# A change to a kernel

A Trainium2 kernel in raw Bass. Each change is traced through the code before it is run; then its result is given, and at the end why.

## The inputs

The reference program's inputs, by name, type and shape:

~~~text
x: float32 [4, 1024, 256]
ctx_1024: float32 [4, 64, 256]
g_xattn: float32 [1]
g_ffn: float32 [1]
L0_xattn_Wq: float32 [256, 256]
L0_xattn_Wk: float32 [256, 256]
L0_xattn_Wv: float32 [256, 256]
L0_xattn_gru_wih: float32 [768, 256]
L0_xattn_gru_whh: float32 [768, 256]
L0_xattn_gru_bih: float32 [768]
L0_xattn_gru_bhh: float32 [768]
L0_xattn_slot_norm_w: float32 [256]
L0_xattn_input_norm_w: float32 [256]
L0_ffn_gate_w: float32 [16, 256]
L0_ffn_up_w: float32 [16, 1024, 256]
L0_ffn_up_b: float32 [16, 1024]
L0_ffn_gw: float32 [16, 1024, 256]
L0_ffn_gb: float32 [16, 1024]
L0_ffn_down_w: float32 [16, 256, 1024]
L0_ffn_down_b: float32 [16, 256]
L0_ffn_sh_gate_w: float32 [512, 256]
L0_ffn_sh_up_w: float32 [512, 256]
L0_ffn_sh_down_w: float32 [256, 512]
~~~

## The kernel

This version passes the check below. Parts that the changes do not touch are left out, as marked.

~~~python
import concourse.bass as bass
from concourse import mybir
from contextlib import ExitStack
F32 = mybir.dt.float32
F32R = mybir.dt.float32r
F16 = mybir.dt.float16
I32 = mybir.dt.int32
U32 = mybir.dt.uint32
ALU = mybir.AluOpType
ACT = mybir.ActivationFunctionType
AX = mybir.AxisListType.X
P = 128
# ... lines 13 to 33 left out
def flamingo_kernel(nc, x, ctx_tok, tanh_in, wq, wk_t, wv_t, wih_t, whh_t, vectors, gate_t,
                    w_expert, gate_b, up_b, down_b, w_shared, out):
    T, D = x.shape
    M = ctx_tok.shape[0]
    B = 4
    MB = M // B
    KC = D // P
    G = T // GROUP
    PAIRS = B // 2
    GPP = G // PAIRS
    ITERS = 3
    SCALE = float(D) ** -0.5
    RMS_EPS, LN_EPS, ATTN_EPS = 1e-6, 1e-5, 1e-6
    assert KC == 2 and MB == 64 and T // B == 2 * GROUP and GPP == 4
    NB = GPP * BLK
    LOW = 32
    NR = LOW + NB
    NT = GPP * BLK
    E = gate_t.shape[1]
    CAP = -(-T // E) * 2
    WCOL = 6 * P
    FS = w_shared.shape[1]
# ... lines 56 to 71 left out
    assert G * E == P and CAP == AW * BW and E % BLK == 0 and FS == BLK == 4
    with ExitStack() as whole:
# ... lines 74 to 78 left out
        class Region:
            def __init__(self, start, end):
                self.at, self.end = START + start, START + end
            def __call__(self, name, shape, dt=F32):
                size = 2 if dt == F16 else 4
# ... lines 84 to 95 left out
        O = 544
# ... lines 97 to 99 left out
        vw_hi = att("vw_hi", [P, PAIRS, 2, 3 * D], F32R)
# ... lines 101 to 106 left out
        vw_lo = att("vw_lo", [P, PAIRS, 2, 3 * D], F32R)
# ... lines 108 to 123 left out
        attn = loop("attn", [P, PAIRS, 2, 2 * GROUP], F32R)
# ... lines 125 to 144 left out
        same_e = before_end("same_e", [P, P])
        before = before_end("before", [P, P])
# ... lines 147 to 151 left out
        sh_lo = sh_place("sh_lo", [P, FS, WCOL], F32R)
        sh_full = Region(O + 123904, O + 148480)("sh_full", [P, FS, WCOL])
        sh_hi = sh_place("sh_hi", [P, FS, WCOL], F32R)
        work = Region(O + 181248, O + 197632)("work", [P, 8, GROUP])
        small_place = Region(O + 208896, O + 212096)
        stats2 = small_place("stats2", [P, G * BLK, 6])
        mv2 = small_place("mv2", [P, G * BLK, 2])
        var2 = small_place("var2", [P, G * BLK])
        rstd2 = small_place("rstd2", [P, G * BLK])
        shift2 = small_place("shift2", [P, G * BLK])
# ... lines 162 to 169 stand in the diff
        four_i = small_place("four_i", [P, BW, BLK], I32)
        own_e = small_place("own_e", [P, BW, BLK])
        tok_i = small_place("tok_i", [P, NW], I32)
        tok_f = small_place("tok_f", [P, NW])
        idx_all = small_place("idx_all", [P, E, BLK], U32)
        idx_in = small_place("idx_in", [P, BLK], U32)
        idx_out = small_place("idx_out", [P, BLK], U32)
        weight = small_place("weight", [P, BLK, 1])
        after_gru = Region(O + 105472, O + 123904)
        hid_hi = after_gru("hid_hi", [P, FS, GROUP], F32R)
# ... lines 180 to 185 stand in the diff
        silu = after_state("silu", [P, 2, GROUP])
        hid = after_state("hid", [P, 2, GROUP])
        after_attn = Region(O + 197632, O + 208896)
        got = after_attn("got", [P, BLK, ROW])
        y = after_attn("y", [P, BLK, D])
# ... lines 191 to 197 left out
        lists = Region(O + 32768, O + 32768 + GPP * GROUP * 4)
        hi_f = lists("hi_f", [P, GROUP], F16)
        lo_f = lists("lo_f", [P, GROUP], F16)
        tok_h = lists("tok_h", [P, NW, E], F16)
# ... lines 202 to 219 left out
        def sum_squares(pe, run, pair, g4, wait_read=None):
# ... lines 221 to 223 left out
            for blk in range(BLK):
                col = (pair * GPP + g4) * BLK + blk
# ... lines 226 to 237 left out
        G1 = GPP
# ... lines 239 to 253 left out
        with ExitStack() as setup:
# ... lines 255 to 270 left out
            vw_f = first("vw_f", [P, PAIRS, 3 * D])
# ... lines 272 to 300 left out
            C_PICK = 12 + 2 * GPP + 4
# ... lines 302 to 317 left out
            def _(act):
# ... lines 319 to 348 left out
                for n in range(2 * PAIRS):
# ... lines 350 to 352 left out
                act.wait_ge(e_w, 3 + 2 * PAIRS)
# ... lines 354 to 363 left out
            def _(pool):
# ... lines 365 to 382 left out
                for j in (*range(GPP), *range(LOW // BLK, LOW // BLK + GPP)):
# ... lines 384 to 410 left out
            def _(pe):
# ... lines 412 to 434 left out
                for n in range(2 * PAIRS):
# ... lines 436 to 500 left out
        with ExitStack() as main:
# ... lines 502 to 506 left out
            small = side[:, 0, :]
            logit = side[:, 1, :]
            egate, eup, edown, exps = wide[:, 0:2, :], wide[:, 2:4, :], down, side
            m_r, m_z, m_h, m_x = (sem(f"m_{n}") for n in "rzhx")
            a_r, a_z, a_h, a_n = (sem(f"a_{n}") for n in "rzhn")
            v_q = sem("v_q")
            v_pre, v_mix, v_new = (sem(f"v_{n}") for n in ("pre", "mix", "new"))
# ... lines 514 to 518 left out
            m_score, m_rms, m_csum = sem("m_score"), sem("m_rms"), sem("m_csum")
# ... lines 520 to 525 left out
            d_attn = [sem(f"d_attn{h}") for h in range(2)]
            DMA_ATTN = 2 * 2 * 16
# ... lines 528 to 535 left out
            UNITS = 2 * G
            def tokens(pair, g4):
                g = pair * GPP + g4
                return slice(g * GROUP, (g + 1) * GROUP)
            LAST = ITERS - 1
            RUN_UNITS = ITERS * UNITS
            TURN = LAST * UNITS + 2 * GPP
# ... lines 543 to 565 left out
            def digits(part, n):
                return part.bitcast(F16).rearrange("p (w q n e) -> p (w q) n e", q=QS, n=n, e=BLK)
# ... lines 568 to 570 left out
            hot_a1 = slots[:, :, 0:HOT_K].bitcast(F16).rearrange("p k (w n e) -> p k w n e", n=AW, e=BLK)
            hot_b0 = digits(flat_raw[:, 0:HOT_B], BW)
            hot_b1 = (digits(flat_raw[:, HOT_B:HOT_B + HOT_B // 2], BW), digits(flat_got[:, 0:HOT_B // 2], BW))
            assert HOT_B * 3 // 2 <= HALF_F * WCOL and HOT_B // 2 <= BLK * ROW and HOT_K <= GPP * GROUP
            l_sh, l_gw = sem("l_sh"), sem("l_gw")
# ... lines 576 to 578 left out
            p2 = sem("p2")
            t_tok, t_h = sem("t_tok"), sem("t_h")
            v2 = sem("v2")
            v_x1, v_st, v_ln, a_norm, v_norm = (
                sem(n) for n in ("v_x1", "v_st", "v_ln", "a_norm", "v_norm"))
            a_hh, m_sub, a_hlo, v_hlo = sem("a_hh"), sem("m_sub"), sem("a_hlo"), sem("v_hlo")
            p_gw, p_sh, a_sh, p_neg, p_bit = (sem(n) for n in ("p_gw", "p_sh", "a_sh", "p_neg", "p_bit"))
# ... lines 586 to 589 left out
            v_tot, m_tot, v_slot, t_slot = sem("v_tot"), sem("m_tot"), sem("v_slot"), sem("t_slot")
# ... lines 591 to 601 left out
            def x_part(g, k):
                if g < GPP:
# ... lines 604 to 610 left out
                return (a_hlo, g + 1) if g < G - 1 else (v_hlo, 1)
            CHAINS = ((0, 1, 2), (3, 4), (5,), (6,), (7,))
            CHAIN_OF = (0, 0, 0, 1, 1, 2, 3, 4)
            def gate_bank(f):
                return wide[:, f % 2 * 2, :]
# ... lines 616 to 622 stand in the diff
            @block.sync
            def _(sp):
                for g in range(G1, G):
                    sp.dma_start(x_tile(g), xv[g]).then_inc(l_x1[g - G1], 16)
                def move_attention(s, pair, h):
                    half = slice(h * GROUP, (h + 1) * GROUP)
                    sp.wait_ge(v_alo, 2 * s + h + 1)
                    for b in range(2):
                        sp.dma_start(attn[rows_of(b), pair, b, half].bitcast(F32), rms_c[rows_of(b), h, :]).then_inc(d_attn[h], 16)
                        sp.dma_start(attn[rows_of(1 - b), pair, b, half].bitcast(F32), expo[rows_of(b), half]).then_inc(d_attn[h], 16)
                def load_x(g):
                    if g < GPP:
                        sp.wait_ge(m_x, LAST * UNITS + 2 * (g + 1))
                    elif g < GPP + 2:
                        sp.wait_ge(m_x, TURN)
                    else:
                        sp.wait_ge(v_x1, g - 1)
                    for k in range(KC):
                        sp.dma_start(x_part(g, k), xv[g][:, :, k * P:(k + 1) * P]).then_inc(l_xg[g], 16)
                def store_x1(g):
                    sp.wait_ge(v_x1, g + 1)
                    for k in range(KC):
                        sp.dma_start(orows[g][:, :, k * P:(k + 1) * P],
                                     slots[:, k, group_of(g)].rearrange("p (b q) -> p b q", q=P)).then_inc(w_x1, 16)
                with sp.Fori(0, LAST) as it:
                    for pair in range(PAIRS):
                        for h in range(2):
# ... lines 650 to 656 stand in the diff
                load_x(GPP - 1)
                for h in range(2):
                    sp.wait_ge(d_attn[h], DMA_ATTN * PAIRS * ITERS)
                def store_h(g):
                    if g < G - 1:
                        sp.wait_ge(a_norm, g + 1)
# ... lines 663 to 669 stand in the diff
                for g in range(3):
                    store_x1(g)
                store_h(0)
                store_x1(3)
                store_h(1)
                load_x(6)
# ... lines 676 to 678 left out
                load_x(7)
# ... lines 680 to 684 left out
                sp.wait_ge(v_new, ITERS * G + 1)
# ... lines 686 to 715 left out
            def _(pool):
# ... lines 717 to 729 left out
                with pool.Fori(0, ITERS - 1) as it:
# ... lines 731 to 737 left out
                        add_squares(pool, g)
                        pool.wait_ge(s_hi, run + 1)
                        nc.gpsimd.tensor_tensor(slots_lo[:, :, sl], slots[:, :, sl], slots_hi[:, :, sl].bitcast(F32),
                                                ALU.subtract).then_inc(s_lo, 1)
                def iota_select(dst, src, op, fill, base):
# ... lines 743 to 748 stand in the diff
                pool.wait_ge(m_x, TURN)
                pool.wait_ge(v_alo, 2 * PAIRS * ITERS)
                nc.gpsimd.memset(gw_hi[:, :, :].bitcast(F32), 0.0).then_inc(p2, 1)
                nc.gpsimd.memset(gw_lo[:, :, :].bitcast(F32), 0.0).then_inc(p2, 1)
                nc.gpsimd.memset(same_e[:, :], 0.0).then_inc(p2, 1)
                nc.gpsimd.memset(neg_f[:, :], 0.0).then_inc(p_neg, 1)
                for u in range(32):
                    nc.gpsimd.memset(bit_f[:, u:u + 1], float(1 << (29 - u)) if u < 30 else 0.0)
                    last = nc.gpsimd.memset(bit_i[:, u:u + 1], 1 << (28 - u) if u < 29 else 0)
                last.then_inc(p_bit, 1)
                pool.wait_ge(p_neg, 1)
                nc.gpsimd.affine_select(out=neg_f[:, :], in_=neg_f[:, :], compare_op=ALU.not_equal, fill=-1.0,
# ... lines 761 to 768 stand in the diff
                pool.wait_ge(p_gw, 1)
                nc.gpsimd.tensor_tensor(gw_lo[:, :, P - E:P], gw_f[:, :, :], gw_hi[:, :, P - E:P].bitcast(F32),
                                        ALU.subtract).then_inc(p_gw, 1)
                for n in range(1 - G, G):
                    pool.wait_ge(p2, 3 + n + G - 1)
                    iota_select(same_e, same_e, ALU.not_equal, 1.0, -E * n)
                pool.wait_ge(p2, 3 + 2 * G - 1)
                iota_select(before, same_e, ALU.is_ge, 0.0, -1)
                nc.gpsimd.iota(part_i[:, :], pattern=[[0, 1]], base=0, channel_multiplier=1).then_inc(p2, 1)
                nc.gpsimd.iota(four_i[:, :, :], pattern=[[0, BW], [1, BLK]], base=0, channel_multiplier=0).then_inc(p2, 1)
                nc.gpsimd.iota(tok_i[:, :], pattern=[[P, BLK], [GROUP, G]], base=-HALF_T,
# ... lines 780 to 790 stand in the diff
                for i in range(2):
                    pool.wait_ge(w_rows[i], 16 * G // 2)
                nc.gpsimd.tensor_copy(idx_in[:, :], idx_all[:, 0, :]).then_inc(p_idx, 1)
                pool.wait_ge(p_idx, 1)
# ... lines 795 to 800 stand in the diff
                        .then_inc(p_idx, 1)
                    pool.wait_ge(p_idx, e + 1)
                    pool.sem_inc(p_step, 1)
                    for j in range(BLK):
                        pool.indirect_dma_start(got[:, j, :], None, rows,
# ... lines 806 to 832 left out
            def _(pe):
                def gru_unit(it, pair, g4, c, between=None):
                    u = it * UNITS + (pair * GPP + g4) * 2 + c
# ... lines 836 to 838 left out
                    if c == 0:
                        pe.wait_ge(s_hi, it * G + pair * GPP + g4 + 1)
                        pe.wait_ge(s_lo, it * G + pair * GPP + g4 + 1)
# ... lines 842 to 855 left out
                    def wait_attention():
                        pe.wait_ge(d_attn[g4 % 2], DMA_ATTN * (2 * it + pair + 1))
                    pe.wait_ge(a_r, u + 1)
                    from_slots(gate_r, c, False)
                    if c == 0 and g4 == 0:
                        pe.wait_ge(a_z, u + 1)
# ... lines 862 to 867 left out
                    else:
# ... lines 869 to 871 left out
                        pe.wait_ge(a_z, u + 1)
# ... lines 873 to 878 left out
                    pe.wait_ge(v_pre, u + 1)
                    from_attention(gate_x, 4 + c, True).then_inc(m_x, 1)
                def scores(s, pair, split_before, first=False):
                    if not first:
                        pe.wait_ge(v_attn, 2 * s)
                    for h in range(2):
                        for part in (s_hi, s_lo):
                            pe.wait_ge(part, split_before + GPP - 1 + h)
# ... lines 887 to 894 left out
                        last.then_inc(m_score, 1)
# ... lines 896 to 919 left out
                def half_iteration(it, pair, softmax, more):
                    s = 2 * it + pair + 1
                    turn = softmax and not more
                    first_run = G * it + GPP * pair + G
                    gru_unit(it, pair, 0, 0)
                    gru_unit(it, pair, 0, 1)
                    if softmax:
                        sum_squares(pe, first_run - 1, 1 - pair, GPP - 1, (v_ms, s))
                        scores(s, 1 - pair, first_run - GPP)
                        turn_rms(s)
                    gru_unit(it, pair, 1, 0, (lambda: spread_rms(s, 0)) if softmax else None)
                    if softmax:
                        spread_rms(s, 1)
                    gru_unit(it, pair, 1, 1)
                    if more:
                        sum_squares(pe, first_run, pair, 0, (v_ms, s + 1))
                    if turn:
                        turn_slots(0, (v_mul, 2 * s + 2))
                    gru_unit(it, pair, 2, 0, (lambda: column_sums(s)) if softmax else None)
                    if softmax:
                        turn_rec(s)
                    def spread_after_slots():
                        if turn:
                            pe.wait_ge(v_x1, 1)
                        spread_rec(s)
                    gru_unit(it, pair, 2, 1, spread_after_slots if softmax else None)
                    if more:
                        sum_squares(pe, first_run + 1, pair, 1, (v_ms, s + 1))
                    if turn:
                        turn_slots(1, (v_attn, 2 * s + 2))
                    gru_unit(it, pair, 3, 0)
                    gru_unit(it, pair, 3, 1, (lambda: turn_slots(2, (v_dia2, s + 1))) if turn else None)
# ... lines 952 to 964 left out
                def turn_slots(g, *free):
                    pe.wait_ge(v_new, LAST * G + g + 2)
                    for wait in free:
                        pe.wait_ge(*wait)
                    for k in range(KC):
                        last = turn_block(g, k)
                    last.then_inc(t_tok, 1)
# ... lines 972 to 985 left out
                with pe.Fori(0, ITERS - 1) as it:
                    half_iteration(it, 0, True, True)
                    half_iteration(it, 1, True, True)
                half_iteration(ITERS - 1, 0, True, False)
                def turn_h(g, *free):
                    if g < G - 1:
                        pe.wait_ge(a_norm, g + 1)
                    else:
                        pe.wait_ge(v_norm, 1)
                    for wait in free:
                        pe.wait_ge(*wait)
                    for b in range(BLK):
                        for k in range(KC):
                            last = nc.tensor.matmul(h_banks(g)[:, k, b * P:(b + 1) * P], hg[:, g % 2, b, k * P:(k + 1) * P],
                                                    ident[:, :], start=(b == 0), stop=(b == BLK - 1), is_transpose=True,
                                                    skip_group_check=True)
                    last.then_inc(t_h, 1)
                def router(g):
                    pe.wait_ge(*h_low_done(g))
                    sl = group_of(g)
                    c0 = P - E - g * E
                    n = 0
                    for k in range(KC):
                        for w, h in ((gw_hi, slots_hi), (gw_hi, slots_lo), (gw_lo, slots_hi)):
                            n += 1
                            last = nc.tensor.matmul(logit[:, :], w[:, k, c0:c0 + P], h[:, k, sl],
                                                    start=(g == 0 and n == 1), stop=(g == G - 1 and n == 3 * KC))
                    return last
                def into_hidden(n, g, f, between=None):
                    sl = bass.ds(g * GROUP, GROUP)
                    for bank, s_m, s_v, c in ((gate_bank(f), m_g, a_silu, 0), (up_bank(f), m_u, v_hid, 2)):
                        pe.wait_ge(s_v, n + 1)
                        m = 0
                        for k in range(KC):
                            if c == 2 and k == 1 and between is not None:
                                between()
                            cols = slice((c + k) * P, (c + k + 1) * P)
                            for w, h in ((sh_hi, slots_hi), (sh_hi, slots_lo), (sh_lo, slots_hi)):
                                m += 1
                                last = nc.tensor.matmul(bank, w[:, f, cols], h[:, k, sl],
                                                        start=(m == 1), stop=(m == 3 * KC))
                        last.then_inc(s_m, 1)
                def out_of_hidden(n, g, f):
# ... lines 1029 to 1031 left out
                    for b in range(BLK):
                        tok = slice(b * P, (b + 1) * P)
                        for m, (h, w) in enumerate(((hid_hi, sh_hi), (hid_lo, sh_hi), (hid_hi, sh_lo))):
                            last = nc.tensor.matmul(down[:, b // 2, (b % 2) * D:(b % 2 + 1) * D], h[:, f, tok],
                                                    w[:, f, 4 * P:6 * P], start=(f == 0 and m == 0 and b % 2 == 0),
                                                    stop=(f == FS - 1 and m == 2), skip_group_check=True)
                    last.then_inc(m_dn, 1)
                def body(g, f, between=None):
                    n = g * FS + f
                    into_hidden(n + LAG, g + (f + LAG) // FS, (f + LAG) % FS, between)
                    out_of_hidden(n, g, f)
                def counting_body(g, f):
                    u = (g * FS + f) * 2 + LAG
                    body(g, f, lambda: count_product(u))
                    count_product(u + 1)
                def count_product(u):
                    pe.wait_ge(v_cnt, u + 1)
                    count_mm().then_inc(m_cnt, 1)
                pe.sem_inc(m_dn, FS)
                pe.sem_inc(k_dn, FE)
                def subtract_hi(g):
                    pe.wait_ge(a_hh, g + 1)
                    for k in range(KC):
                        last = nc.tensor.matmul(h_banks(g)[:, k, :], neg_i[:, :], slots_hi[:, k, group_of(g)],
# ... lines 1056 to 1063 stand in the diff
                pe.wait_ge(p_neg, 3)
                gru_unit(LAST, 1, 1, 1, lambda: subtract_hi(0))
                turn_h(1, (a_hlo, 1))
                gru_unit(LAST, 1, 2, 0, lambda: subtract_hi(1))
                turn_slots(5, (v_x1, 5))
                turn_h(2, (a_hlo, 2))
                gru_unit(LAST, 1, 2, 1, lambda: subtract_hi(2))
                turn_h(3, (a_hlo, 3))
                gru_unit(LAST, 1, 3, 0, lambda: subtract_hi(3))
                turn_slots(6, (v_x1, 6))
# ... lines 1074 to 1106 stand in the diff
                for i in range(G_BIS * FS, EDGE):
                    counting_body(i // FS, i % FS)
                def late_body(i):
# ... lines 1110 to 1120 stand in the diff
                for c in range(BLK):
                    last = nc.tensor.transpose(logit[:, c * P:(c + 1) * P], slot[:, c * P:(c + 1) * P], ident[:, :])
                last.then_inc(t_slot, 1)
                late_body(EDGE + 3)
                def token_ids(i):
                    pe.wait_ge(v_hot, i + 1)
                    for q in range(E // BLK):
                        for w in range(HW):
# ... lines 1129 to 1134 left out
                            last = nc.tensor.matmul(small[:, q * BW * BLK:(q + 1) * BW * BLK],
# ... lines 1136 to 1216 left out
                N = G * FS
# ... lines 1218 to 1224 left out
                for i in range(N - LAG, N):
                    out_of_hidden(i, i // FS, i % FS)
# ... lines 1227 to 1237 left out
            def _(act):
                def gru_unit(it, pair, g4, c, scales=None, meanwhile=(), after=()):
                    u = it * UNITS + (pair * GPP + g4) * 2 + c
                    act.wait_ge(v_q, u + 2)
                    act.wait_ge(m_r, u + 1)
                    nc.scalar.activation(tr[:, c, :], gate_r[:, :], ACT.Tanh, bias=half_b_rz[:, c:c + 1],
                                         scale=0.5).then_inc(a_r, 1)
                    act.wait_ge(m_z, u + 1)
                    nc.scalar.activation(tz[:, g4 % 2, c, :], gate_z[:, :], ACT.Tanh, bias=half_b_rz[:, 2 + c:3 + c],
                                         scale=0.5).then_inc(a_z, 1)
                    if scales is not None:
                        scales()
                    act.wait_ge(m_h, u + 1)
                    nc.scalar.activation(hb[:, c, :], gate_h[:, :], ACT.Identity, bias=half_b_hn[:, c:c + 1],
                                         scale=0.5).then_inc(a_h, 1)
                    for step in meanwhile:
                        step()
                    act.wait_ge(v_pre, u + 2)
                    nc.scalar.activation(nn[:, c, :], pre[:, :], ACT.Tanh, bias=b_xn[:, c:c + 1]).then_inc(a_n, 1)
                    for step in after:
                        step()
                def slots_high(it, pair, g4):
                    act.wait_ge(v_new, it * G + pair * GPP + g4 + 2)
                    sl = tokens(pair, g4)
                    nc.scalar.activation(slots_hi[:, :, sl], slots[:, :, sl], ACT.Copy).then_inc(s_hi, 1)
                def copy_rms(s, h, first=False):
                    act.wait_ge(m_rms, 2 * s + h + 1)
                    if not first:
                        act.wait_ge(d_attn[h], DMA_ATTN * s)
# ... lines 1267 to 1275 left out
                def half_iteration(it, pair, softmax, more=True):
# ... lines 1277 to 1279 left out
                    def last_high():
                        if pair == 0:
                            act.wait_ge(s_lo, (it + 1) * G - 1)
                            slots_high(it - 1, 1, GPP - 1)
                        else:
                            slots_high(it, 0, GPP - 1)
                    gru_unit(it, pair, 0, 0, None, (last_high,) if softmax else ())
                    gru_unit(it, pair, 0, 1)
                    if softmax:
                        gru_unit(it, pair, 1, 0, lambda: copy_rms(s, 0), high(0), (lambda: copy_rms(s, 1),))
                        gru_unit(it, pair, 1, 1, None, (lambda: exponentials(s),))
                    else:
                        gru_unit(it, pair, 1, 0, None, high(0))
                        gru_unit(it, pair, 1, 1)
                    gru_unit(it, pair, 2, 0, None, high(1))
                    gru_unit(it, pair, 2, 1, None, tuple((lambda h=h: attention_hi(s, h)) for h in range(2)) if softmax else ())
                    to_sigmoid = () if more else (lambda: nc.scalar.preload_act_table(ACT.Sigmoid),)
                    gru_unit(it, pair, 3, 0, None, high(2) + to_sigmoid)
                    gru_unit(it, pair, 3, 1)
                for free in (a_r, a_z, a_h):
# ... lines 1300 to 1324 left out
                with act.Fori(0, ITERS - 1) as it:
                    half_iteration(it, 0, True)
                    half_iteration(it, 1, True)
                half_iteration(ITERS - 1, 0, True, more=False)
                def shared_hi(f):
                    act.wait_ge(l_sh, 16)
                    nc.scalar.activation(sh_hi[:, f, :], sh_full[:, f, :], ACT.Copy).then_inc(a_sh, 1)
                def normalise_x1(g):
                    act.wait_ge(v_ln, CHAIN_OF[g] + 1)
                    if g >= 2:
                        act.wait_ge(w_rows[g % 2], 16 * (g // 2))
                        act.wait_ge(t_h, g - 1)
                    else:
                        act.wait_ge(d_attn[g], DMA_ATTN * PAIRS * ITERS)
                    for b in range(BLK):
                        t = g * BLK + b
                        last = nc.scalar.activation(hg[:, g % 2, b, :].rearrange("p (k q) -> p k q", k=KC),
                                                    slots[:, :, t * P:(t + 1) * P], ACT.Identity,
                                                    bias=shift2[:, t:t + 1], scale=rstd2[:, t:t + 1])
                    last.then_inc(a_norm, 1)
                def high(g):
                    act.wait_ge(t_h, g + 1)
# ... lines 1347 to 1350 left out
                def hidden(n, f):
# ... lines 1352 to 1356 left out
                    nc.scalar.activation(hid_hi[:, f % FS, :], hid[:, f % 2, :], ACT.Copy).then_inc(a_hid, 1)
                def scale_sums(g):
                    act.wait_ge(m_dn, (g + 2) * FS)
                    if g > 0:
                        act.wait_ge(w_y, 16 * g)
                    nc.scalar.activation(y[:, :, :].rearrange("p b d -> p (b d)"),
                                         down[:, :, :].rearrange("p a c -> p (a c)"), ACT.Copy,
                                         scale=tanh_g[:, 1:2]).then_inc(a_y, 1)
# ... lines 1365 to 1371 left out
                gru_unit(LAST, 1, 0, 0, None, steps((shared_hi, 0), (shared_hi, 1)))
                gru_unit(LAST, 1, 0, 1, None, steps((shared_hi, 2), (shared_hi, 3)), steps((normalise_x1, 0)))
                gru_unit(LAST, 1, 1, 0, None, steps((normalise_x1, 1)), steps((high, 0)))
                gru_unit(LAST, 1, 1, 1, lambda: low(0), steps((normalise_x1, 2)), steps((high, 1)))
                gru_unit(LAST, 1, 2, 0, lambda: low(1), steps((normalise_x1, 3)), steps((high, 2)))
                gru_unit(LAST, 1, 2, 1, lambda: low(2), steps((normalise_x1, 4)), steps((high, 3)))
                gru_unit(LAST, 1, 3, 0, lambda: low(3), steps((normalise_x1, 5)), steps((high, 4)))
                gru_unit(LAST, 1, 3, 1, lambda: low(4), steps((normalise_x1, 6)))
# ... lines 1380 to 1396 left out
                for g in range(G - 1):
                    for f in range(FS):
                        n = g * FS + f + LAG
# ... lines 1400 to 1402 left out
                            for q in range(1, E // BLK, 2):
                                act.dma_start(idv[:, :, q, :], ids_sb[:, q, :]).then_inc(w_ids, 16)
                        if g == G - 2:
                            act.wait_ge(m_u, (G - 2) * FS)
                            split(0, f)
# ... lines 1408 to 1414 stand in the diff
                def expert(e, more):
                    for f in range(FE):
                        n = e * FE + f
                        act.wait_ge(k_g, n + 1)
                        act.wait_ge(k_hid, n + 1)
# ... lines 1420 to 1424 left out
                        elif more:
                            split(e + 1, f - (FE - AHEAD))
                        act.wait_ge(k_hid, n + 3)
                        act.wait_ge(k_dn, n + 1 + FE - RING)
                        nc.scalar.activation(hid_hi[:, f % RING, :], hid[:, f % 2, :], ACT.Copy).then_inc(k_hi, 1)
# ... lines 1430 to 1435 stand in the diff
                with act.Fori(0, E - 1) as e:
                    expert(e, True)
                e = E - 1
                for m in range(2 * FE):
                    f, n = m % FE, e * FE + m
# ... lines 1441 to 1450 left out
            def _(dve):
                def gru_group(it, pair, g4, first=(), second=()):
                    g = it * G + pair * GPP + g4
                    sl = tokens(pair, g4)
                    for c, between in enumerate((first, second)):
                        u = it * UNITS + (pair * GPP + g4) * 2 + c
                        dve.wait_ge(a_r, u + 2)
                        dve.wait_ge(a_h, u + 2)
                        nc.vector.scalar_tensor_tensor(pre[:, :], tr[:, c, :], 1.0, hb[:, c, :], ALU.add,
                                                       ALU.mult).then_inc(v_q, 1)
                        dve.wait_ge(v_q, u + 3)
                        dve.wait_ge(m_x, u + 1)
                        nc.vector.tensor_tensor(pre[:, :], pre[:, :], gate_x[:, :], ALU.add).then_inc(v_pre, 1)
                        for step in between:
                            step()
                    dve.wait_ge(a_n, u + 1)
                    nc.vector.tensor_tensor(dif[:, :, :], slots[:, :, sl], nn[:, :, :], ALU.subtract).then_inc(v_mix, 1)
                    dve.wait_ge(v_mix, 2 * g + 1)
                    dve.wait_ge(a_z, u + 2)
                    nc.vector.scalar_tensor_tensor(dif[:, :, :], tz[:, g4 % 2, :, :], 1.0, dif[:, :, :], ALU.add,
                                                   ALU.mult).then_inc(v_mix, 1)
                    dve.wait_ge(v_mix, 2 * g + 2)
                    nc.vector.scalar_tensor_tensor(slots[:, :, sl], dif[:, :, :], 0.5, nn[:, :, :], ALU.mult,
                                                   ALU.add).then_inc(v_new, 1)
                def token_rms(s, pair):
                    dve.wait_ge(s_ss, GPP * (s + 1))
                    cols = slice(pair * GPP * BLK, (pair + 1) * GPP * BLK)
# ... lines 1478 to 1501 left out
                def scale_scores(s, h, first=False):
                    if not first:
                        dve.wait_ge(d_attn[h], DMA_ATTN * s)
                    dve.wait_ge(m_score, 2 * s + h + 1)
# ... lines 1506 to 1538 left out
                def half_iteration(it, pair):
                    s = 2 * it + pair + 1
                    gru_group(it, pair, 0, (), (lambda: token_rms(s, 1 - pair), lambda: spread_steps(s)))
                    gru_group(it, pair, 1, (lambda: scale_scores(s, 0), lambda: scale_scores(s, 1), lambda: maximum(s)),
                              (lambda: token_sum(s),))
                    csum_reciprocal(s)
                    gru_group(it, pair, 2, (lambda: spread_reciprocal(s), lambda: attention_half(s, 0),
                                            lambda: attention_half(s, 1)))
                    gru_group(it, pair, 3, (lambda: attention_lo(s, 0), lambda: attention_lo(s, 1)))
                def add_x(g, parts=range(KC)):
                    dve.wait_ge(l_xg[g], X_AGAIN)
                    for k in parts:
                        dve.wait_ge(t_tok, g + 1 + (k if g == G - 1 else 0))
                        last = nc.vector.scalar_tensor_tensor(
                            slots[:, k, group_of(g)].rearrange("p (b q) -> p b q", q=P),
                            slot_banks(g)[:, k, :].rearrange("p (b q) -> p b q", q=P), tanh_g[:, 0:1],
                            x_part(g, k), ALU.mult, ALU.add)
                    if k == KC - 1:
                        last.then_inc(v_x1, 1)
                def statistics(g):
                    dve.wait_ge(v_x1, g + 1)
                    for t in range(g * BLK, (g + 1) * BLK):
                        nc.vector.bn_stats(stats2[:, t, :], slots[:, :, t * P:(t + 1) * P]).then_inc(v_st, 1)
                def turning_half_iteration():
                    it, pair, s = LAST, 0, 2 * LAST + 1
                    gru_group(it, pair, 0, (), (lambda: token_rms(s, 1 - pair), lambda: spread_steps(s)))
                    gru_group(it, pair, 1, (lambda: scale_scores(s, 0), lambda: scale_scores(s, 1), lambda: maximum(s)),
                              (lambda: token_sum(s),))
                    csum_reciprocal(s)
                    gru_group(it, pair, 2, (lambda: spread_reciprocal(s), lambda: add_x(0), lambda: attention_half(s, 0),
                                            lambda: attention_half(s, 1)), (lambda: add_x(1),))
                    gru_group(it, pair, 3, (lambda: attention_lo(s, 0), lambda: attention_lo(s, 1),
                                            lambda: statistics(0), lambda: statistics(1)), (lambda: add_x(2),))
                dve.sem_inc(v_q, 2)
                dve.sem_inc(v_pre, 1)
# ... lines 1574 to 1603 left out
                with dve.Fori(0, ITERS - 1) as it:
# ... lines 1605 to 1608 left out
                def chain(q):
                    first, last = CHAINS[q][0] * BLK, (CHAINS[q][-1] + 1) * BLK
                    own = slice(first, last)
                    dve.wait_ge(v_st, last)
                    for t in range(first, last):
                        st.add(nc.vector.bn_aggr(mv2[:, t, :], stats2[:, t, :]))
                    st.wait()
                    st.do(nc.vector.tensor_scalar(var2[:, own], mv2[:, own, 1], LN_EPS, None, ALU.add))
                    rsqrt_steps(nc.vector, st.do, rstd2[:, own], var2[:, own], rtmp2[:, own])
                    nc.vector.scalar_tensor_tensor(shift2[:, own], mv2[:, own, 0], -1.0, rstd2[:, own], ALU.mult,
                                                   ALU.mult).then_inc(v_ln, 1)
                def first_x1(g):
                    add_x(g)
                    statistics(g)
                def last_gates(g4, c, *between):
                    u = LAST * UNITS + (GPP + g4) * 2 + c
                    dve.wait_ge(a_r, u + 2)
# ... lines 1626 to 1629 left out
                    dve.wait_ge(m_x, u + 1)
                    nc.vector.tensor_tensor(pre[:, :], pre[:, :], gate_x[:, :], ALU.add).then_inc(v_pre, 1)
                def mix_half(c, done):
                    u, m = LAST * UNITS + G * 2 - 2 + c, 2 * (ITERS * G - 1) + 2 * c
# ... lines 1634 to 1637 left out
                    dve.wait_ge(a_z, u + 2)
                    nc.vector.scalar_tensor_tensor(dif[:, c, :], tz[:, (GPP - 1) % 2, c, :], 1.0, dif[:, c, :], ALU.add,
                                                   ALU.mult).then_inc(v_mix, 1)
                    dve.wait_ge(v_mix, m + 2)
                    nc.vector.scalar_tensor_tensor(slots[:, c, sl], dif[:, c, :], 0.5, nn[:, c, :], ALU.mult,
                                                   ALU.add).then_inc(done, 1)
                dve.sem_inc(v_hid, 2)
# ... lines 1645 to 1652 stand in the diff
                first_x1(6)
                chain(3)
                last_gates(GPP - 1, 1)
                mix_half(0, v_half)
                mix_half(1, v_new)
                first_x1(7)
                chain(4)
# ... lines 1660 to 1676 left out
                dve.wait_ge(p2, 3 + 2 * G + 4)
# ... lines 1678 to 1683 left out
                def bisect_count(u):
                    nc.vector.tensor_scalar(slot[:, :], sg[:, :], cand[:, 0:1].bitcast(F32), 0.0, ALU.is_ge, ALU.add,
                                            accum_out=cnt[:, :]).then_inc(v_cnt, 1)
                def bisect_keep(u):
                    dve.wait_ge(m_cnt, u + 1)
                    nc.vector.tensor_scalar(keep[:, :], small[:, 0:1], float(CAP), bit_f[:, bass.ds(u, 1)], ALU.is_lt,
# ... lines 1690 to 1700 left out
                def low_part(n, f):
                    dve.wait_ge(a_hid, n + 3)
                    nc.vector.tensor_tensor(hid_lo[:, f % FS, :], hid[:, f % 2, :], hid_hi[:, f % FS, :].bitcast(F32),
# ... lines 1704 to 1722 left out
                with dve.Fori(0, G_BIS) as g:
                    for f in range(FS):
                        counting_body(g * FS + f, f)
                for i in range(G_BIS * FS, EDGE):
                    counting_body(i, i)
                thr_f = cand[:, 0:1].bitcast(F32)
                st.add(nc.vector.tensor_scalar(above[:, :], sg[:, :], thr_f, 0.0, ALU.is_gt, ALU.add,
                                               accum_out=tots[:, 0:1]))
                st.do(nc.vector.tensor_scalar(tie[:, :], sg[:, :], thr_f, None, ALU.is_equal))
                st.do(nc.vector.tensor_tensor_scan(count[:, :], ones[:, :], tie[:, :], 0.0, ALU.mult, ALU.add))
                st.do(nc.vector.tensor_copy(tots[:, 1:2], count[:, GROUP - 1:GROUP]))
                dve.sem_inc(v_tot, 1)
                late(EDGE)
                dve.wait_ge(m_tot, 1)
                st.add(nc.vector.tensor_scalar(offs[:, 0:1], small[:, 1:2], -1.0, float(CAP), ALU.mult, ALU.add))
                st.do(nc.vector.tensor_copy(offs[:, 1:2], small[:, 2:3]))
# ... lines 1739 to 1742 left out
                st.do(nc.vector.tensor_copy(tots[:, 2:3], count[:, GROUP - 1:GROUP]))
                dve.sem_inc(v_tot, 1)
                late(EDGE + 1)
                dve.wait_ge(m_tot, 2)
                st.do(nc.vector.tensor_scalar(offs[:, 2:3], small[:, 3:4], -1.0 - BIG, None, ALU.add))
# ... lines 1748 to 1795 left out
                st.do(nc.vector.tensor_tensor(
                    diag[:, :, :, :], small[:, 0:E * BW].rearrange("p (q b e) -> p q b e", b=BW, e=BLK),
# ... lines 1798 to 1805 left out
                N = G * FS
# ... lines 1807 to 1838 left out
                def expert(e, more):
                    for f in range(FE):
# ... lines 1841 to 1849 left out
                        elif more:
# ... lines 1851 to 1902 left out
def kernel(x, ctx_1024, g_xattn, g_ffn, L0_xattn_Wq, L0_xattn_Wk, L0_xattn_Wv, L0_xattn_gru_wih, L0_xattn_gru_whh,
# ... lines 1904 to 1912 left out
    host = {
# ... lines 1914 to 1929 left out
        "w_shared": _ffn_layout(_np.asarray(L0_ffn_sh_gate_w), _np.asarray(L0_ffn_sh_up_w),
# ... lines 1931 to 1942 left out
~~~

## The check

Each version is built for the chip and then run in the instruction-level simulator with its race detector on. The run must end, and the outputs must be finite and agree with the reference within bounds. A version can fail by a data race, a semaphore race, a deadlock, NaN or inf, wrong values, a read of memory that it has not written, or a refusal by the build. The simulator fills memory that was never written with NaN and refuses most reads of bytes that still belong to an earlier tile.

## Change 1, to the kernel above

~~~diff
--- before.py
+++ after.py
@@ -162,8 +162,8 @@
         rtmp2 = small_place("rtmp2", [P, G * BLK])
         cand = small_place("cand", [P, 1], I32)
         keep = small_place("keep", [P, 1], I32)
-        cnt = small_place("cnt", [P, 1])
-        tots = small_place("tots", [P, 4])
+        cnt = small_place("cnt", [P, 1], F16)
+        tots = small_place("tots", [P, 4], F16)
         offs = small_place("offs", [P, 4])
         part_i = small_place("part_i", [P, 1], I32)
         part_f = small_place("part_f", [P, 1])
@@ -180,6 +180,8 @@
         hid_lo = after_gru("hid_lo", [P, FS, GROUP], F32R)
         b_gate = after_gru("b_gate", [P, E, FE])
         b_up = after_gru("b_up", [P, E, FE])
+        same_h = after_gru("same_h", [P, P], F16)
+        before_h = after_gru("before_h", [P, P], F16)
         ids_sb = after_gru("ids_sb", [P, E // BLK, BW], U32)
         after_state = Region(O + 148480, O + 181248)
         raw = after_state("raw", [P, FE, WCOL])
@@ -616,7 +618,7 @@
             def up_bank(f):
                 return wide[:, f % 2 * 2 + 1, :]
             def count_mm():
-                return nc.tensor.matmul(small[:, 0:1], same_e[:, :], cnt[:, :], start=True, stop=True)
+                return nc.tensor.matmul(small[:, 0:1], same_h[:, :], cnt[:, :], start=True, stop=True)
             def half_slice(h):
                 return slice(h * HALF_F, (h + 1) * HALF_F)
             block = main.enter_context(nc.Block())
@@ -650,7 +652,10 @@
                             move_attention(2 * it + pair, pair, h)
                 for h in range(2):
                     move_attention(2 * LAST, 0, h)
-                for g in range(GPP - 1):
+                load_x(0)
+                sp.wait_ge(m_score, 2 * PAIRS * ITERS)
+                sp.dma_start(sh_full[:, :, :], w_shared).then_inc(l_sh, 16)
+                for g in range(1, GPP - 1):
                     load_x(g)
                 for h in range(2):
                     move_attention(2 * LAST + 1, 1, h)
@@ -663,7 +668,6 @@
                     else:
                         sp.wait_ge(v_norm, 1)
                     sp.dma_start(hrows[g], hg[:, g % 2, :, :]).then_inc(w_rows[g % 2], 16)
-                sp.dma_start(sh_full[:, :, :], w_shared).then_inc(l_sh, 16)
                 load_x(GPP)
                 load_x(GPP + 1)
                 sp.dma_start(gw_f[:, :, :], gate_t.rearrange("(k p) e -> p k e", p=P)).then_inc(l_gw, 16)
@@ -743,6 +747,11 @@
                     nc.gpsimd.affine_select(out=dst[:, :], in_=src[:, :], compare_op=op, fill=fill, base=base,
                                             pattern=[[1, P]], channel_multiplier=-1).then_inc(p2, 1)
                 def shared_lo(f):
+                    if f == 0:
+                        pool.wait_ge(v_pre, LAST * UNITS + 2 * GPP + 3)
+                    else:
+                        pool.wait_ge(v_pre, LAST * UNITS + 2 * (GPP + f) + 2)
+                    pool.wait_ge(t_tok, GPP + f)
                     pool.wait_ge(a_sh, f + 1)
                     nc.gpsimd.tensor_tensor(sh_lo[:, f, :], sh_full[:, f, :], sh_hi[:, f, :].bitcast(F32),
                                             ALU.subtract).then_inc(p_sh, 1)
@@ -761,8 +770,6 @@
                                         base=0, pattern=[[-1, P]], channel_multiplier=1).then_inc(p_neg, 1)
                 pool.wait_ge(p_neg, 2)
                 nc.gpsimd.tensor_copy(neg_i[:, :], neg_f[:, :]).then_inc(p_neg, 1)
-                for f in range(FS):
-                    shared_lo(f)
                 pool.wait_ge(l_gw, 16)
                 pool.wait_ge(p2, 2)
                 nc.gpsimd.tensor_copy(gw_hi[:, :, P - E:P], gw_f[:, :, :]).then_inc(p_gw, 1)
@@ -780,11 +787,16 @@
                                channel_multiplier=1).then_inc(p2, 1)
                 pool.wait_ge(p2, 3 + 2 * G + 3)
                 nc.gpsimd.tensor_copy(tok_f[:, :], tok_i[:, :]).then_inc(p2, 1)
+                for f in range(FS):
+                    shared_lo(f)
+                pool.wait_ge(m_x, RUN_UNITS)
+                nc.gpsimd.tensor_copy(same_h[:, :], same_e[:, :]).then_inc(p2, 1)
+                nc.gpsimd.tensor_copy(before_h[:, :], before[:, :]).then_inc(p2, 1)
                 def add_y(g):
                     pool.wait_ge(a_y, g + 2)
                     pool.dma_start(orows[g], y[:, :, :], accum_op=ALU.add).then_inc(w_y, 16)
                 pool.wait_ge(w_x1, 16 * KC * G)
-                for g in range(G - 1):
+                for g in range(G - 2):
                     add_y(g)
                 pool.wait_ge(l_idx, 16)
                 pool.wait_ge(w_score, 16 * BLK)
@@ -795,6 +807,7 @@
                 for j in range(BLK):
                     pool.indirect_dma_start(got[:, j, :], None, rows,
                                             bass.IndirectOffsetOnAxis(idx_in[:, j:j + 1], 0)).then_inc(g_in_, 16)
+                add_y(G - 2)
                 add_y(G - 1)
                 def gather(e):
                     nc.gpsimd.tensor_copy(idx_in[:, :], idx_all[:, bass.ds(e, 1), :].rearrange("p a j -> p (a j)"))\
@@ -1056,8 +1069,7 @@
                                                 start=False, stop=True, skip_group_check=True)
                     last.then_inc(m_sub, 1)
                 gru_unit(LAST, 1, 0, 0)
-                gru_unit(LAST, 1, 0, 1)
-                turn_slots(3, (v_x1, 2))
+                gru_unit(LAST, 1, 0, 1, lambda: turn_slots(3, (v_x1, 2)))
                 gru_unit(LAST, 1, 1, 0)
                 turn_slots(4, (v_x1, 4))
                 turn_h(0, (v_x1, 3))
@@ -1074,33 +1086,31 @@
                 turn_h(4, (a_hlo, 4))
                 gru_unit(LAST, 1, 3, 1, lambda: subtract_hi(4))
                 turn_h(5, (v_x1, 7))
-                turn_h(6, (a_r, RUN_UNITS + 1), (a_z, RUN_UNITS + 1))
                 pe.wait_ge(p_gw, 2)
                 pe.wait_ge(a_hlo, 5)
                 router(0)
+                turn_h(6, (a_r, RUN_UNITS + 1), (a_z, RUN_UNITS + 1))
+                router(1)
                 subtract_hi(5)
-                router(1)
-                subtract_hi(6)
                 pe.wait_ge(v_half, 1)
                 pe.wait_ge(a_h, RUN_UNITS + 1)
                 turn_block(G - 1, 0).then_inc(t_tok, 1)
-                router(2)
+                subtract_hi(6)
                 pe.wait_ge(v_new, LAST * G + G + 1)
                 pe.wait_ge(v_pre, RUN_UNITS + 1)
                 turn_block(G - 1, 1).then_inc(t_tok, 1)
-                router(3)
-                router(4)
-                router(5)
+                for g in range(2, 7):
+                    router(g)
+                pe.wait_ge(p_sh, FS)
+                into_hidden(0, 0, 0)
                 turn_h(7, (a_hlo, 6))
-                router(6)
                 router(7).then_inc(m_log, 1)
-                pe.wait_ge(p2, 3 + 2 * G)
-                pe.wait_ge(p_sh, FS)
-                into_hidden(0, 0, 0, lambda: count_product(0))
-                into_hidden(1, 0, 1, lambda: count_product(1))
+                pe.wait_ge(p2, 3 + 2 * G + 6)
+                into_hidden(1, 0, 1, lambda: count_product(0))
                 for c in range(BLK):
                     last = nc.tensor.transpose(logit[:, c * P:(c + 1) * P], sg[:, c * P:(c + 1) * P], ident[:, :])
                 last.then_inc(t_score, 1)
+                count_product(1)
                 with pe.Fori(0, G_BIS) as g:
                     for f in range(FS):
                         counting_body(g, f)
@@ -1110,11 +1120,11 @@
                     body(i // FS, i % FS)
                 late_body(EDGE)
                 pe.wait_ge(v_tot, 1)
-                nc.tensor.matmul(small[:, 1:2], same_e[:, :], tots[:, 0:1], start=True, stop=True)
-                nc.tensor.matmul(small[:, 2:3], before[:, :], tots[:, 1:2], start=True, stop=True).then_inc(m_tot, 1)
+                nc.tensor.matmul(small[:, 1:2], same_h[:, :], tots[:, 0:1], start=True, stop=True)
+                nc.tensor.matmul(small[:, 2:3], before_h[:, :], tots[:, 1:2], start=True, stop=True).then_inc(m_tot, 1)
                 late_body(EDGE + 1)
                 pe.wait_ge(v_tot, 2)
-                nc.tensor.matmul(small[:, 3:4], before[:, :], tots[:, 2:3], start=True, stop=True).then_inc(m_tot, 1)
+                nc.tensor.matmul(small[:, 3:4], before_h[:, :], tots[:, 2:3], start=True, stop=True).then_inc(m_tot, 1)
                 late_body(EDGE + 2)
                 pe.wait_ge(v_slot, 1)
                 pe.wait_ge(a_score, 1)
@@ -1408,7 +1418,6 @@
                     scale_sums(g)
                 hidden(G * FS - 2, FS - 2)
                 hidden(G * FS - 1, FS - 1)
-                scale_sums(G - 1)
                 def rows_hi(e):
                     act.wait_ge(t_xt, e + 1)
                     nc.scalar.activation(xt_hi[:, :, :], exps[:, :, :], ACT.Copy).then_inc(a_xt, 1)
@@ -1430,6 +1439,7 @@
                     if more:
                         rows_hi(e + 1)
                 rows_hi(0)
+                scale_sums(G - 1)
                 for f in range(HALF_F, AHEAD):
                     split(0, f)
                 act.wait_ge(l_b, 32)
@@ -1645,8 +1655,8 @@
                 dve.sem_inc(k_out, 1)
                 dve.sem_inc(k_hid, 2)
                 statistics(2)
-                gru_group(LAST, 1, 0, (lambda: chain(0),))
-                first_x1(3)
+                gru_group(LAST, 1, 0, (lambda: chain(0),), (lambda: add_x(3),))
+                statistics(3)
                 gru_group(LAST, 1, 1, (lambda: first_x1(4), lambda: chain(1)))
                 gru_group(LAST, 1, 2, (lambda: first_x1(5), lambda: chain(2)))
                 last_gates(GPP - 1, 0)
~~~

### Trace

1. The hunks in order.
 - `cnt` and `tots` become F16 (SBUF, `small_place`).
 - `same_h` and `before_h` ([P, P] F16) are added in `after_gru`.
 - `count_mm` multiplies `same_h` by `cnt` into `small[:, 0:1]`.
 - SP: `load_x(0)`, then a wait on `m_score`, then the `sh_full` load (`l_sh`), which moves up from after the `d_attn` waits.
 - Pool `shared_lo` gains waits on `v_pre` and `t_tok`, and its loop moves after `tok_f`. Two copies with `p2` increments follow a wait on `m_x`.
 - Pool: `add_y(G - 2)` moves behind the first gather.
 - PE: `turn_slots(3)` moves inside unit (0, 1). `turn_h(6)`, `subtract_hi(5)`, `subtract_hi(6)`, the routers, `into_hidden(0)` and `count_product(1)` are reordered, and the `p2` wait is raised.
 - The `small[:, 1:4]` products use the F16 matrices.
 - ACT: `scale_sums(G - 1)` moves after `rows_hi(0)`.
 - DVE: `add_x(3)` moves inside group (1, 0).

2. Sizes. `G = 8` and `E = 16`. `stats2[:, t, :]` over blocks of P makes GROUP 512, so T = 4096. `after_gru` is 123904 - 105472 = 18432 bytes. `hid_hi` and `hid_lo` take 8192 each. `raw`, `silu` and `hid` bound FE by (32768 - 8192)/3072 = 8, so `b_gate` and `b_up` take at most 512 each. The new tiles take 256 each, giving 17920. `ids_sb` takes 16·BW bytes, and `small[:, 0:E * BW]` inside one 512-column bank bounds BW by 32, so the total is at most 18432. It fits.

3. Alignment. `cnt` is now 2 bytes and `tots` 8, in front of the fp32 tile `offs`. Does `offs` start at a multiple of 4? The Trainium skill's page on SBUF requires element alignment for every operand. The placement arithmetic of `Region.__call__` is left out, so rounding cannot be checked. This stays a risk and is no finding.

4. F16 values. `cnt` is a count over 512 columns, at most 512. `tots[:, 0:1]` and `tots[:, 1:2]` are likewise at most 512, as is the scan end in `tots[:, 2:3]`. fp16 holds integers up to 2048 exactly. VectorE computes in fp32 and rounds at the output. The matrices hold 0 and 1, and PSUM accumulates in fp32, so `small` gets the same numbers. Both matmul operands are F16, which is a legal pair. Whether the builder objects to an F16 `accum_out` is not visible.

5. `p2` by hand. Three memsets give 3, fifteen selects give 18 and `before` gives 19. Three iotas give 22 and `tok_f` gives 23, which is DVE's `3 + 2 * G + 4`. The two copies give 24 and 25, which is PE's `3 + 2 * G + 6`. Can DVE's wait for 23 be met by a copy's increment instead? The copies issue after `tok_f`, behind all of `shared_lo` and `m_x` 48. Each Q7 core takes the instructions in order and completion needs all eight, so 23 is `tok_f`. The copies read `same_e` and `before` after `pool.wait_ge(p2, 3 + 2 * G + 3)`, which covers those writes across the cores.

6. Bytes under `same_h`. `pool.wait_ge(m_x, RUN_UNITS)` is 48, the last `from_attention(gate_x, ...)`. PE completes matmuls in order, so every earlier GRU matmul read is over. The earlier owner of those bytes is left out. PE first reads `same_h` in `count_product(0)`, and `before_h` later still, behind `p2` 25.

7. The `sh_full` load. `scores` runs for s = 0..5 with two increments each, so `2 * PAIRS * ITERS = 12` is the last one. It sits in `half_iteration(ITERS - 1, 0, True, False)` after group 0. Can SP stall in a cycle? `load_x(0)` waits `m_x` 34, which group 0 gives. The scores need `v_attn` 10 from the previous step, whose moves SP has already issued. `move_attention(5, ...)` follows the load and needs only `v_alo` from DVE. No cycle. Do score tiles, or `expo` and `rms_c`, lie under O + 123904? Their placement is left out. The selected semaphore fits memory read only by the score matmuls, and nothing printed contradicts that.

8. `shared_lo` waits. `v_pre` starts at 1, so unit u brings it to u + 2. f = 0 wants 32 + 8 + 3 = 43 (u = 41) and `t_tok` 4. f = 1 wants 44 and 5, f = 2 wants 46 and 6, f = 3 wants 48 and 7. `t_tok` 7 comes from `turn_slots(6, (v_x1, 6))` before unit (3, 1). Does any of these producers wait on `p_sh`? PE first waits on it at `pe.wait_ge(p_sh, FS)`, after all of them. `p_neg` 3 and `p_gw` 2 now precede the loop on Pool, so the GRU units are not held by it. `a_sh` comes from ACT in unit (0, 1) at the latest. Closed.

9. `turn_slots(3)` in unit (0, 1), u = 41. It waits `v_new` 16 + 3 + 2 = 21, given by DVE's last group of pair 0, and `v_x1` 2, given there too. DVE's `add_x(3)` sits after its `v_pre` increment for u = 41. It waits `t_tok` 4, from the callback PE runs in that unit, and `l_xg[3]`, whose `load_x(3)` needs `m_x` 40. The `slots` write comes after PE's transpose read. `turn_slots(4, (v_x1, 4))` comes after unit 42, whose `m_x` needs `v_pre` 43, already given before `add_x(3)`. `statistics(3)` still precedes `chain(1)`, which waits `v_st`. Nothing forms a cycle.

10. PE tail. `turn_h(6)` follows `a_hlo` 5 and `router(0)`. ACT's `low(4)` and `normalise_x1(6)` belong to unit (3, 1), before any need for `t_h` 7. `subtract_hi(6)` now follows `turn_block(G - 1, 0)`, whose inputs are `v_half` and `a_h`, so it is not held by it.
 `into_hidden(0, 0, 0)` writes `wide[:, 0]` and `wide[:, 1]` before `turn_h(7)`. Are those banks still being read? `turn_h(6)` waits `a_r` and `a_z`, which indicates it uses the r and z banks. `router(6)` waits `h_low_done(6) = (a_hlo, 7)` before `into_hidden(0)`, so the low part of group 6 is done.
 `turn_block(G - 1, ...)` waits `a_h` and `v_pre`, so it uses the h and x banks, which DVE's `add_x(7)` reads. `into_hidden(1)` uses `wide[:, 2:4]` and follows `turn_h(7)`, which waits `v_norm`. This closes if r and z are the first two banks. That assignment is left out, and the reverse would be a bank conflict.

11. Counting. `count_product(0)` waits `v_cnt` 1 inside `into_hidden(1)`, so `sg` exists before its transposes overwrite `logit`. `count_product(1)` comes later, still before the loop's u = 2. `small` and `logit` are separate halves of `side`. `a_silu` and `v_hid` for `into_hidden(1)` do not depend on count 1; `v_hid` starts at 2.

12. `y` order. `scale_sums(6)` wants `w_y` 96, the six `add_y` calls 0..5 that `range(G - 2)` still issues before the gather. `scale_sums(7)` wants 112, which needs `add_y(6)`, issued after the gather. `rows_hi(0)` needs that gather and PE's row transposes into `side`, not `down`. Pool's gather waits do not include `a_y` 9. A deadlock would need PE to wait for `a_y` 9 before those transposes. That code is left out, but `down` is first needed by `edown`, and the `hid_hi` for it follows `scale_sums(G - 1)` on ACT.

13. Weighing. No printed line shows a fault. The counts 25, 12, 43..48 and 96/112 all match. The riskiest new access is the early `into_hidden(0, 0, 0)` write to `wide[:, 0:2]`, closed by `router(6)`'s wait on `a_hlo` 7. Residual risks are the memory under `sh_full`, the alignment of `offs` and the F16 accumulator. The forecast is a pass.

Verdict before the run: it passes the check (chance of passing: 68 in 100).

### Result

The version failed with a data race.

~~~text
RaceCondition: Single-core race (core 0)
WRITE(work_106) without proper synchronization with prior op READ(expo_75) that updates d_attn1 to 352, but this WRITE only waited on d_attn1 >= 320. The prior op is SDMA packets on HWDGE queue of SP (qSPDynamicHW) engines 0,1,2,3,4,5,6,7,8,9,10,11,12,13,14,15 (#66 on engine 0).
Prior Instruction I-648 :  SP DMACopy out=[dt.float32@attn_77_set+264704:[[4096, 64], [1, 512]]] in=[dt.float32@expo_75_set+512:[[1024, 64], [1, 512]]] queue=qSPDynamicHW mode=Copy oob_is_err=True cce_op=AluOpType.bypass single_packet=False ant_dge_precooked=False  update:S[d_attn1]+=16
Current Instruction I-4762 : ACT Activation out=[dt.float32@work_106_set+512:[[4096, 128], [1, 256]]] in=[dt.float32@slots_51_set+256:[[8192, 128], [4096, 2], [1, 128]], dt.float32@shift2_111_set+2:[[32, 128], [1, 1]], dt.float32@rstd2_110_set+2:[[32, 128], [1, 1]], 0] func=ActivationFunctionType.Identity 
~~~

## Trying a fix

The ACT write is `normalise_x1(0)`: `shift2` offset 2 means t = 2, so block 2 of `hg[:, 0]`. The SDMA read is step 5's move of `expo` half 1: d_attn1 goes from 320 to 336 to 352. So `hg[:, 0]` covers both `expo` halves, but ACT waits for 384 on `d_attn[0]` alone. Before the change, `shared_hi` supplied the rest: SP loaded `sh_full` after waiting for 384 on both semaphores, so `l_sh` ordered ACT behind both moves. The moved `sp.dma_start(sh_full[:, :, :], w_shared)` precedes them. The repair must order that write after both halves. A direct wait keeps the early load. On Pool, `l_gw` still follows SP's two waits before `before` is written, so no such wait is needed there.

~~~diff
--- before.py
+++ after.py
@@ -1346,5 +1346,6 @@
                         act.wait_ge(t_h, g - 1)
                     else:
-                        act.wait_ge(d_attn[g], DMA_ATTN * PAIRS * ITERS)
+                        for h in range(2):
+                            act.wait_ge(d_attn[h], DMA_ATTN * PAIRS * ITERS)
                     for b in range(BLK):
                         t = g * BLK + b
~~~

Both counts end at 384, so ACT starts the write only after every packet of both moves. No cycle arises: the moves need `v_alo` 12, which DVE gives in the last group of pair 0, and `load_x(2)` needs `m_x` 38; neither waits for this write. Risks are another order that came only through `l_sh`, likely for the bytes under `sh_hi` or `sh_lo`, and a fault in the reordered PE tail. The printed counts favour a pass. Chance of passing: 77 in 100.

The patched version passed the check.

The run confirms that the wait on both `d_attn` semaphores removes the race and that the kernel then ends with right values; the patched version was not run on a chip. It cures the fault and keeps the early `sh_full` load. As before the change, `normalise_x1(0)` starts only after the moves of both halves are done. For g = 1 both waits now repeat waits that ACT has already made for g = 0. The lines that place `expo` and `hg` are left out: the message shows that block 2 of `hg[:, 0]` meets half 1 of `expo`, while the overlap with half 0 is inferred.

## Why change 1 failed

An engine that overwrites a DMA's source must be ordered after that DMA's reads. The full increment of the DMA's semaphore gives that order, whether the engine waits for it directly or, as with `l_sh` before the change, for something issued behind such a wait. The Trainium skill's DMA page says that only the full count shows a transfer is done. A chip has the same unordered overwrite of a DMA source. Whether the timing ever realises it is not run.

The trace in hindsight. Step 7 went wrong. It asked whether the moved `sh_full` load could stall SP, and what memory it overwrites, but never what a wait on `l_sh` had proved to its readers. Step 1 had noted that the load "moves up from after the `d_attn` waits", and step 8 used `a_sh` without looking at the wait on `l_sh` behind it.

The printed code gave the hint. `act.wait_ge(d_attn[g], ...)` in `normalise_x1` signals that `hg` reuses memory of those moves. For g = 0 it names one half only, while the `for b in range(BLK)` loop writes 4 · 256 = 1024 columns. `v_ln` 1 does not help: `chain(0)` needs groups 0 to 2, whose `load_x` calls precede the s = 5 moves. The patched version names both halves at the write itself.

Step 13 named a PE bank write as the riskiest access, and its "No printed line shows a fault" overlooked the lost order, which the printed lines show; the overlap of the bytes is only hinted at there. Step 9 misplaced `v_x1` 2: DVE gives it with `add_x(1)` in the third group of pair 0, not in the last, which does not change that step's conclusion. The counts in steps 5, 8 and 12 hold.

To carry over. When a DMA is moved ahead of waits on its issuing queue, list every engine that waits on its semaphore and check which later reads and writes, on that engine or on one that waits for it, relied on those earlier waits being implied by it.
